# A change to a kernel

A Trainium2 kernel in Tile for eight cores. Each change is traced through the code before it is run; then its result is given, and at the end why.

## The inputs

From the reference program:

~~~python
kernel_name = 'mk_rec_standalone_d1_rec_r8_cb001e'
_drawn_inputs = setup_float32
def setup_float32(seed: int=0):
    np.random.seed(seed)
    _w = jnp.asarray
    def _rec_inputs():
        import jax
        import jax.numpy as jnp
        _rk = jax.random.key(0)
        r_inputs = -0.000849101 + 1.0004 * jax.random.normal(jax.random.fold_in(_rk, 1), (512, 39, 16), jnp.float32)
        return r_inputs
    r_inputs = _rec_inputs()
    def _L0_rec_setup():
        import jax, jax.numpy as jnp
        import numpy as np
        B, F0, D = (256, 39, 16)
        LAYER_SIZES = [128, 128, 128]
        key = jax.random.key(0)
        ks = jax.random.split(key, 1 + 2 * len(LAYER_SIZES))
        inputs = jax.random.normal(ks[0], (B, F0, D), dtype=jnp.float32)
        out = {'inputs': inputs}
        field_nums = [F0]
        for i, size in enumerate(LAYER_SIZES):
            fk = field_nums[-1]
            fan_in = F0 * fk
            scale = np.sqrt(2.0 / (fan_in + size)).astype(np.float32)
            out[f'w{i}'] = jax.random.normal(ks[1 + 2 * i], (F0, fk, size), dtype=jnp.float32) * scale
            out[f'b{i}'] = jnp.zeros((size,), dtype=jnp.float32)
            field_nums.append(size // 2)
        return out
    _L0_rec_all = _L0_rec_setup()
    _L0_rec_in = {k: v for k, v in _L0_rec_all.items() if k in ('w0', 'w1', 'w2', 'b0', 'b1', 'b2')}
    del _L0_rec_all
    return {'r_inputs': r_inputs, 'L0_rec_w0': _L0_rec_in['w0'], 'L0_rec_w1': _L0_rec_in['w1'], 'L0_rec_w2': _L0_rec_in['w2'], 'L0_rec_b0': _L0_rec_in['b0'], 'L0_rec_b1': _L0_rec_in['b1'], 'L0_rec_b2': _L0_rec_in['b2']}
def setup_float32(seed=0):
    import zlib
    import numpy as np
    out = dict(_drawn_inputs(seed))
    spreads = {'L0_rec_b0': (0.0, 0.1), 'L0_rec_b1': (0.0, 0.1), 'L0_rec_b2': (0.0, 0.1)}
    factors = {}
    for name, (base, spread) in spreads.items():
        noise = np.random.default_rng([zlib.crc32(name.encode()), seed]).standard_normal(out[name].shape)
        drawn = base * np.exp(spread * noise) if base else spread * noise
        out[name] = jnp.asarray(drawn.astype(out[name].dtype))
    for name, factor in factors.items():
        out[name] = (out[name] * factor).astype(out[name].dtype)
    return out
def setup_inputs():
    return {k: jnp.asarray(v).astype(jnp.bfloat16) for k, v in setup_float32(0).items()}
~~~

## The kernel

This version passes the check below.

~~~python
from contextlib import ExitStack
import concourse.bass as bass
import ml_dtypes
import numpy as np
from concourse import mybir
BF = mybir.dt.bfloat16
F32 = mybir.dt.float32
ALU = mybir.AluOpType
ACTF = mybir.ActivationFunctionType
AX = mybir.AxisListType
EQ = ALU.is_equal
BLOC = 64
NC = 4
NB = BLOC // NC
N = NB * 16
H = BLOC // 2
FIELDS = [list(range(a, a + 15, 2)) for a in (0, 1, 16, 17)] + [list(range(31, 39))]
XA, XB, XP, GG = 0, 2, 7, 9
def input_shard_spec():
    return {"r_inputs": (("core_a", "core_b", "hbm"), None, None)}
def tables():
    tab = np.zeros((49, 11, 128), np.float32)
    spare = [(i, list(range(i, 7))[a:a + 2]) for i in range(7) for a in range(0, 7 - i, 2)]
    for kl in range(16):
        i, js = spare[kl]
        for h8 in range(8):
            p = 8 * kl + h8
            for g in range(2):
                tab[2 * kl + g, XA + g, p] = 1
                if h8:
                    tab[2 * kl + g, XP + g, p] = 1
                elif g < len(js):
                    j = js[g]
                    tab[32 + j, XP + g, p] = 1
                    tab[7 * i + j, GG + g, p] = 1
                    tab[7 * j + i, GG + g, p] = 1
            for t in range(5):
                tab[FIELDS[t][h8] if t < 4 or h8 else 32 + i, XB + t, p] = 1
    return tab.astype(ml_dtypes.bfloat16)
def kernel(tc, ins, outs):
    nc = tc.nc
    x, out = ins["r_inputs"], outs[0]
    w0, w1, w2 = ins["L0_rec_w0"], ins["L0_rec_w1"], ins["L0_rec_w2"]
    bs = [ins["L0_rec_b0"], ins["L0_rec_b1"], ins["L0_rec_b2"]]
    tab_d = nc.inline_tensor(tables())
    with tc.sbuf_pool(name="c", bufs=1) as cp, tc.sbuf_pool(name="zp", bufs=6) as zp, \
            tc.tile_pool(name="dr", bufs=1, space=bass.MemoryType.DRAM) as dr, \
            tc.tile_pool(name="pz", bufs=3, space=bass.MemoryType.PSUM) as pz, \
            tc.tile_pool(name="pb", bufs=4, space=bass.MemoryType.PSUM) as pb, \
            tc.tile_pool(name="ps", bufs=1, space=bass.MemoryType.PSUM) as ps, \
            tc.manual_schedule():
        xA = cp.tile([128, NB, 16], BF, name="xA")
        x0 = cp.tile([39, BLOC, 16], BF, name="x0")
        tab = cp.tile([128, 9, 128], BF, name="tab")
        gg = cp.tile([49, 2, 128], BF, name="gg")
        spr = cp.tile([128, 4, 16, 8], BF, name="spr")
        xs = dr.tile([39, H * 16], BF, name="xs")
        w0s = cp.tile([128, 5, 2, 128], BF, name="w0s")
        wT = cp.tile([128, 4, 128], BF, name="wT")
        w0c = cp.tile([49, 128], BF, name="w0c")
        w4 = cp.tile([128, 2, 128], BF, name="w4")
        bb = cp.tile([128, 3], BF, name="bb")
        bias = cp.tile([128, 3], F32, name="bias")
        wl = [cp.tile([128, 5, 4, 128], BF, name=f"wl{i}") for i in range(2)]
        xb = cp.tile([128, 2, 5, 2 * N], BF, name="xb")
        xa = cp.tile([128, 2, 2, 2 * N], BF, name="xa")
        xp = cp.tile([128, 2, 2, 2 * N], BF, name="xp")
        r = [cp.tile([128, BLOC, 16], BF, name=f"r{i}") for i in range(3)]
        xk = [cp.tile([128, 2, 4, 2 * N], BF, name=f"xk{i}") for i in range(2)]
        S = [cp.tile([128, BLOC], BF, name=f"S{i}") for i in range(3)]
        one = cp.tile([128, 1], BF, name="one")
        ident = cp.tile([128, 128], BF, name="ident")
        idm = cp.tile([128, 16, 8], BF, name="idm")
        mask = cp.tile([128, 1], F32, name="mask")
        pre = cp.tile([1, 1], BF, name="pre")
        x0f = x0[:].rearrange("p b d -> p (b d)")
        idmf = idm[:].rearrange("p k h -> p (k h)")
        def cols(c):
            return slice(c * N, (c + 1) * N)
        def at(tile, s, c):
            return tile[:, c // 2, s, (c % 2) * N:(c % 2 + 1) * N]
        def fields(w, t):
            f = FIELDS[t]
            return w[f[0]:f[-1] + 1:f[1] - f[0]]
        def ldx(eng, lo, hi):
            eng.dma_start(out=x0[:, lo:hi], in_=x[lo:hi].rearrange("b h d -> h b d"))
        def ldw0(eng, t):
            if t in (1, 3):
                eng.dma_start(out=w0s[:, t, 1], in_=fields(w0, t)[:, 1:32:2, :].rearrange("h k s -> k h s"))
            else:
                eng.dma_start(out=w0s[:, t].rearrange("p g s -> p (g s)"),
                              in_=fields(w0, t)[:, 0:32, :].rearrange("h (k g) s -> k h (g s)", g=2))
        def ldwT(eng, i):
            if i < 2:
                eng.dma_start(out=wT[:, i], in_=w0[1:32:2, 16 * i:16 * i + 15:2, :])
            else:
                eng.dma_start(out=wT[:, i], in_=w0[i - 2:32:2, 31:39, :])
        def ldw(eng, i, t):
            eng.dma_start(out=wl[i][:, t].rearrange("p g s -> p (g s)"),
                          in_=fields((w1, w2)[i], t).rearrange("h (k g) s -> k h (g s)", g=4))
        def zero_fill(eng, t):
            eng.memset(t.bitcast(F32), 0.0)
        def ldbias(eng, i):
            eng.dma_start(out=bb[:, i:i + 1], in_=bs[i][:].rearrange("(s o) -> s o", o=1))
        nc.vector.memset(one[:], 1.0)
        zero_fill(nc.gpsimd, xA[:].rearrange("p b d -> p (b d)"))
        zero_fill(nc.vector, tab[:, 0:5].rearrange("p u m -> p (u m)"))
        zero_fill(nc.gpsimd, tab[:, 5:9].rearrange("p u m -> p (u m)"))
        nc.sync.dma_start(out=xA[0:39], in_=x[0:NB].rearrange("b h d -> h b d"))
        nc.sync.dma_start(out=tab[0:39], in_=tab_d[0:39, 0:9])
        ldx(nc.sync, NB, H)
        ldw0(nc.sync, 0)
        ldw0(nc.sync, 2)
        nc.sync.dma_start(out=xs[:].rearrange("h (b d) -> h b d", d=16), in_=x[H:].rearrange("b h d -> h b d"))
        nc.sync.dma_start(out=gg[:], in_=tab_d[:, GG:GG + 2])
        ldw0(nc.sync, 1)
        ldw0(nc.sync, 3)
        ldbias(nc.sync, 0)
        ldwT(nc.gpsimd, 0)
        ldwT(nc.gpsimd, 1)
        ldw0(nc.gpsimd, 4)
        ldwT(nc.gpsimd, 2)
        ldwT(nc.gpsimd, 3)
        nc.gpsimd.dma_start(out=w0c[:], in_=w0[32:39, 32:39, :])
        nc.gpsimd.affine_select(out=ident[:], in_=one[:].to_broadcast([128, 128]), pattern=[[-1, 128]], base=0,
                                channel_multiplier=1, compare_op=EQ, fill=0.0)
        nc.gpsimd.tensor_copy(idm[:], ident[:].rearrange("p (k h) -> p k h", h=8))
        nc.gpsimd.memset(idm[:, :, 0], 0.0)
        nc.gpsimd.affine_select(out=spr[:], in_=one[:].rearrange("p (a b c) -> p a b c", b=1, c=1).to_broadcast([128, 4, 16, 8]),
                                pattern=[[-1, 4], [-4, 16], [0, 8]], base=0, channel_multiplier=1, compare_op=EQ, fill=0.0)
        nc.vector.memset(S[0][0:64], 0.0)
        nc.vector.memset(S[1][0:64], 0.0)
        nc.scalar.activation(pre[:], one[0:1, :], ACTF.Relu)
        def busy(n):
            pw = ps.tile([128, 512], F32, name="s")
            for _ in range(n):
                nc.tensor.matmul(pw[:], one[:].to_broadcast([128, 128]), one[:].to_broadcast([128, 512]), start=True, stop=True)
        busy(6)
        def rep(us, q, dst, copy):
            w = q.stop - q.start
            p = pb.tile([128, 512], F32, name="pb")
            for i, u in enumerate(us):
                nc.tensor.matmul(p[:, i * w:(i + 1) * w], tab[0:39 if q.start else 128, u],
                                 x0f[:, q] if q.start else xA[:].rearrange("p b d -> p (b d)"), start=True, stop=True)
            copy(dst, p[:, 0:len(us) * w] if len(us) == 1 else p[:].rearrange("p (u n) -> p u n", u=len(us)))
        act, dve = nc.scalar.copy, nc.vector.tensor_copy
        def rep_xa(c, copy):
            rep((XA, XA + 1), cols(c), at(xa, slice(0, 2), c), copy)
        def rep_xb(c, t, copy):
            rep((XB + t, XB + t + 2), cols(c), at(xb, slice(t, t + 3, 2), c), copy)
        def rep_xp(c, copy):
            rep((XP, XP + 1), cols(c), at(xp, slice(0, 2), c), copy)
        def rep_x4(c, copy):
            rep((XB + 4,), cols(c), at(xb, 4, c), copy)
        def half(c):
            return slice((c % 2) * N, (c % 2 + 1) * N)
        def mult(eng, dst, a, b):
            eng.tensor_tensor(dst, a, b, op=ALU.mult)
        def prod0(p, q, part, eng):
            n = q.stop - q.start
            b, a, e = xb[:, p, :, q], xa[:, p, :, q], xp[:, p, :, q]
            zt = zp.tile([128, 2, 2, n] if part == 0 else [128, 2, n], BF, name=f"z{min(part, 1)}_{n}")
            if part == 0:
                mult(eng, zt[:], b[:, 0:3:2].unsqueeze(2).to_broadcast([128, 2, 2, n]), a.unsqueeze(1).to_broadcast([128, 2, 2, n]))
                return [(w0s[:, 2 * i, g], zt[:, i, g]) for i in range(2) for g in range(2)]
            if part == 1:
                mult(eng, zt[:], b[:, 1:4:2], a[:, 1:2].to_broadcast([128, 2, n]))
                return [(w0s[:, 2 * i + 1, 1], zt[:, i]) for i in range(2)]
            mult(eng, zt[:], b[:, 4:5].to_broadcast([128, 2, n]), e)
            return [(w4[:, g], zt[:, g]) for g in range(2)]
        def prod(li, p, q, g0, ng, eng=None):
            n = q.stop - q.start
            t = slice(0, 4) if eng is None else slice(4, 5)
            nt = t.stop - t.start
            zt = zp.tile([128, ng, nt, n], BF, name=f"zt{ng}_{nt}_{n}")
            mult(eng or nc.vector, zt[:], xb[:, p, t, q].unsqueeze(1).to_broadcast([128, ng, nt, n]),
                 xk[li - 1][:, p, g0:g0 + ng, q].unsqueeze(2).to_broadcast([128, ng, nt, n]))
            return [(wl[li - 1][:, t.start + u, g0 + g], zt[:, g, u]) for g in range(ng) for u in range(nt)]
        def mm(z, pairs, first=False, last=False):
            for i, (w, m) in enumerate(pairs):
                nc.tensor.matmul(z, w, m, start=first and i == 0, stop=last and i == len(pairs) - 1)
        def relu(z, li, c, n=1):
            nc.scalar.activation(r[li][:, c * NB:(c + n) * NB].rearrange("p b d -> p (b d)"), z, ACTF.Relu, bias=bias[:, li:li + 1])
        def spread(li, c, n=1):
            rf = r[li][:].rearrange("p b d -> p (b d)")
            q = half(c) if n == 1 else slice(0, 2 * N)
            for g in range(4):
                nc.sync.dma_start(out=xk[li][:, c // 2, g, q], in_=rf[g:64:4, c * N:(c + n) * N].unsqueeze(1).to_broadcast([16, 8, n * N]))
        def zero():
            return pz.tile([128, 2 * N], F32, name="z")
        def dsum(li, c, n=1):
            lo = 64 if li < 2 else 0
            q = slice(c * NB, (c + n) * NB)
            with nc.allow_low_precision("f32 sum of 16, rounded once to the output type"):
                nc.vector.tensor_reduce(S[li][lo:128, q], r[li][lo:128, q], AX.X, ALU.add)
        def asums(n):
            for _ in range(n):
                li, b = sums.pop(0)
                lo = 64 if li < 2 else 0
                with nc.allow_low_precision("f32 sum of 16, rounded once to the output type"):
                    nc.scalar.activation(r[li][lo:, b], r[li][lo:, b], ACTF.Relu, accum_out=S[li][lo:, b:b + 1])
        def drop_spare(i):
            nc.scalar.activation(wl[i][:, 4], wl[i][:, 4], ACTF.Copy, scale=mask[:])
        sums = [(0, b) for b in range(32, 64)] + [(1, b) for b in range(32)]
        h = slice(2 * N, 4 * N)
        def fold():
            p4 = ps.tile([128, 512], F32, name="s")
            nc.tensor.matmul(p4[:, 0:256], idmf, w0s[:, 4].rearrange("p g s -> p (g s)"), start=True, stop=False)
            nc.tensor.matmul(p4[:, 0:256], idmf, wT[:, 2:4].rearrange("p g s -> p (g s)"), start=False, stop=False)
            for g in range(2):
                nc.tensor.matmul(p4[:, 128 * g:128 * g + 128], gg[:, g], w0c[:], start=False, stop=g == 1)
            act(w4[:].rearrange("p g s -> p (g s)"), p4[:, 0:256])
        def spread_pe(c, i, copy):
            p = pb.tile([128, 512], F32, name="pb")
            for g in range(2):
                nc.tensor.matmul(p[:, g * N:(g + 1) * N], spr[:, 2 * i + g].rearrange("p k h -> p (k h)"),
                                 r[0][:, c * NB:(c + 1) * NB].rearrange("p b d -> p (b d)"), start=True, stop=True)
            copy(xk[0][:, c // 2, 2 * i:2 * i + 2, half(c)], p[:].rearrange("p (u n) -> p u n", u=2))
        rep_xa(0, dve)
        rep_xb(0, 0, act)
        nc.vector.tensor_tensor(w0s[:, 0:3:2, 1], w0s[:, 0:3:2, 1], wT[:, 0:2], op=ALU.add)
        rep_xb(0, 1, act)
        rep_xp(0, act)
        rep_x4(0, act)
        lo, hi, both = half(0), half(1), slice(0, 2 * N)
        a0 = prod0(0, lo, 0, nc.vector)
        a1 = prod0(0, lo, 1, nc.vector)
        a2 = prod0(0, lo, 2, nc.vector)
        rep_xa(1, dve)
        fold()
        rep_xb(1, 0, act)
        z0 = zero()
        mm(z0[:, lo], a0, first=True)
        mm(z0[:, lo], a1)
        nc.gpsimd.tensor_copy(bias[:, 0:1], bb[:, 0:1])
        mm(z0[:, lo], a2, last=True)
        relu(z0[:, lo], 0, 0)
        b0 = prod0(0, hi, 0, nc.vector)
        rep_xb(1, 1, act)
        rep_xp(1, act)
        rep_x4(1, act)
        nc.sync.dma_start(out=xa[:, 1].rearrange("p g n -> p (g n)"), in_=xs[0:32].rearrange("(k g) n -> k (g n)", g=2).unsqueeze(1).to_broadcast([16, 8, 4 * N]))
        nc.sync.dma_start(out=x0f[:, 2 * N:], in_=xs[:])
        for a in range(2):
            nc.sync.dma_start(out=xb[:, 1, 2 * a:2 * a + 2].rearrange("p g n -> p (g n)"), in_=xs[16 * a:16 * a + 16].rearrange("(h q) n -> h (q n)", q=2).unsqueeze(0).to_broadcast([16, 8, 4 * N]))
        for t in range(5):
            ldw(nc.gpsimd, 0, t)
        ldbias(nc.sync, 1)
        ldbias(nc.sync, 2)
        with nc.allow_low_precision("0/1"):
            nc.vector.tensor_reduce(mask[:], idmf, AX.X, ALU.max)
        b1 = prod0(0, hi, 1, nc.vector)
        b2 = prod0(0, hi, 2, nc.vector)
        z1 = zero()
        mm(z1[:, hi], b0, first=True)
        spread_pe(0, 0, act)
        mm(z1[:, hi], b1)
        spread_pe(0, 1, dve)
        mm(z1[:, hi], b2, last=True)
        relu(z1[:, hi], 0, 1)
        cd = [(XP, xp[:, 1, 0]), (XP + 1, xp[:, 1, 1]), (XB + 4, xb[:, 1, 4])]
        h = slice(2 * N, 4 * N)
        spread(0, 1)
        for u, dst in cd:
            rep((u,), h, dst, act)
        c0 = prod0(1, both, 0, nc.vector)
        c1 = prod0(1, both, 1, nc.gpsimd)
        zC = zero()
        mm(zC[:], c0, first=True)
        drop_spare(0)
        nc.gpsimd.tensor_copy(bias[:, 1:3], bb[:, 1:3])
        e4 = prod(1, 0, lo, 0, 4, nc.gpsimd)
        e = [prod(1, 0, lo, 0, 1)]
        c2 = prod0(1, both, 2, nc.vector)
        e.append(prod(1, 0, lo, 1, 1))
        zA = zero()
        mm(zA[:, lo], e[0], first=True)
        mm(zC[:], c2)
        mm(zC[:], c1, last=True)
        relu(zC[:], 0, 2, 2)
        spread(0, 2, 2)
        mm(zA[:, lo], e[1])
        e = prod(1, 0, lo, 2, 2)
        mm(zA[:, lo], e)
        mm(zA[:, lo], e4, last=True)
        relu(zA[:, lo], 1, 0)
        for t in range(3):
            ldw(nc.sync, 1, t)
        asums(9)
        zB = zero()
        e = prod(1, 0, hi, 0, 2)
        mm(zB[:, hi], e, first=True)
        e = prod(1, 0, hi, 2, 2)
        e4 = prod(1, 0, hi, 0, 4, nc.gpsimd)
        mm(zB[:, hi], e)
        mm(zB[:, hi], e4, last=True)
        dsum(0, 0, 2)
        relu(zB[:, hi], 1, 1)
        spread(1, 0, 2)
        for t in range(3, 5):
            ldw(nc.sync, 1, t)
        asums(24)
        sizes = (64, 32, 32)
        mine = [cp.tile([k, 128], BF, name=f"mine{i}") for i, k in enumerate(sizes)]
        every = [cp.tile([k, 8, 128], BF, name=f"every{i}") for i, k in enumerate(sizes)]
        orow = out[:, :].rearrange("(r b) s -> b r s", r=8)
        stack = ExitStack()
        def send(cc, i, tp, b0, n, c0):
            act(mine[i][:], tp[0:n, 0:128])
            sem = cc.sems[i]
            inc = cc.remote_dma_broadcast_einops(every[i][:], mine[i][:], remote_sem=sem, repeat="R p f -> S p R f")
            cc.wait_inc(sem, inc, acquire=[every[i][:]])
            nc.sync.dma_start(out=orow[b0:b0 + n, :, c0:c0 + 128], in_=every[i][:])
        def flip(li, b0, n, tp, c0):
            lo = 64 if li < 2 else 0
            nc.tensor.matmul(tp[0:n, c0:c0 + 128 - lo], S[li][:, b0:b0 + n], ident[:, lo:128], start=True, stop=True)
        def layer(li, p):
            z = zero()
            for g in range(4):
                e = prod(li, p, both, g, 1)
                mm(z[:], e, first=g == 0)
                if g % 2:
                    e4 = prod(li, p, both, g - 1, 2, nc.gpsimd)
                    if g == 1:
                        mm(z[:], e4)
            return z, e4
        z, e4 = layer(1, 1)
        mm(z[:], e4, last=True)
        relu(z[:], 1, 2, 2)
        spread(1, 2, 2)
        drop_spare(1)
        asums(20)
        z, e4 = layer(2, 0)
        dsum(1, 2, 2)
        mm(z[:], e4, last=True)
        relu(z[:], 2, 0, 2)
        asums(len(sums))
        z = zero()
        e = [prod(2, 1, both, g, 1) for g in range(2)]
        dsum(2, 0, 2)
        e += [prod(2, 1, both, g, 1) for g in (2, 3)]
        e4 = [prod(2, 1, both, g, 2, nc.gpsimd) for g in (0, 2)]
        mm(z[:], e[0], first=True)
        mm(z[:], e[1])
        mm(z[:], e4[0])
        mm(z[:], e[2])
        cc = stack.enter_context(tc.collective(replica_groups=[list(range(8))], shared_outs=[e[:] for e in every], sems=3))
        tp = ps.tile([128, 512], F32, name="s")
        flip(0, 0, 64, tp, 0)
        flip(1, 0, 64, tp, 64)
        send(cc, 0, tp, 0, 64, 0)
        mm(z[:], e4[1])
        tp = ps.tile([128, 512], F32, name="s")
        flip(2, 0, 32, tp, 0)
        send(cc, 1, tp, 0, 32, 128)
        mm(z[:], e[3], last=True)
        for c, q in ((2, lo), (3, hi)):
            relu(z[:, q], 2, c)
            dsum(2, c)
        tp = ps.tile([128, 512], F32, name="s")
        flip(2, 32, 32, tp, 0)
        send(cc, 2, tp, 32, 32, 128)
        stack.close()
~~~

## The check

Each version is built for the chip and then run in the instruction-level simulator with its race detector on. The run must end, and the outputs must be finite and agree with the reference within bounds. A version can fail by a data race, a semaphore race, a deadlock, NaN or inf, wrong values, a read of memory that it has not written, or a refusal by the build. The simulator fills memory that was never written with NaN and refuses most reads of bytes that still belong to an earlier tile. Tile gives a tile its slot at its first write; tiles of one tag take their slots in the order in which the code first writes them, while other ready work may be reordered; a deadlock over slots is found when the kernel is built.

## Change 1, to the kernel above

~~~diff
--- before.py
+++ after.py
@@ -106,6 +106,8 @@
         zero_fill(nc.gpsimd, xA[:].rearrange("p b d -> p (b d)"))
         zero_fill(nc.vector, tab[:, 0:5].rearrange("p u m -> p (u m)"))
         zero_fill(nc.gpsimd, tab[:, 5:9].rearrange("p u m -> p (u m)"))
+        nc.gpsimd.affine_select(out=ident[:], in_=one[:].to_broadcast([128, 128]), pattern=[[-1, 128]], base=0,
+                                channel_multiplier=1, compare_op=EQ, fill=0.0)
         nc.sync.dma_start(out=xA[0:39], in_=x[0:NB].rearrange("b h d -> h b d"))
         nc.sync.dma_start(out=tab[0:39], in_=tab_d[0:39, 0:9])
         ldx(nc.sync, NB, H)
@@ -119,18 +121,19 @@
         ldwT(nc.gpsimd, 0)
         ldwT(nc.gpsimd, 1)
         ldw0(nc.gpsimd, 4)
+        nc.gpsimd.dma_start(out=w0c[:], in_=w0[32:39, 32:39, :])
         ldwT(nc.gpsimd, 2)
         ldwT(nc.gpsimd, 3)
-        nc.gpsimd.dma_start(out=w0c[:], in_=w0[32:39, 32:39, :])
-        nc.gpsimd.affine_select(out=ident[:], in_=one[:].to_broadcast([128, 128]), pattern=[[-1, 128]], base=0,
-                                channel_multiplier=1, compare_op=EQ, fill=0.0)
-        nc.gpsimd.tensor_copy(idm[:], ident[:].rearrange("p (k h) -> p k h", h=8))
-        nc.gpsimd.memset(idm[:, :, 0], 0.0)
-        nc.gpsimd.affine_select(out=spr[:], in_=one[:].rearrange("p (a b c) -> p a b c", b=1, c=1).to_broadcast([128, 4, 16, 8]),
-                                pattern=[[-1, 4], [-4, 16], [0, 8]], base=0, channel_multiplier=1, compare_op=EQ, fill=0.0)
+        for t in range(5):
+            ldw(nc.gpsimd, 0, t)
         nc.vector.memset(S[0][0:64], 0.0)
         nc.vector.memset(S[1][0:64], 0.0)
         nc.scalar.activation(pre[:], one[0:1, :], ACTF.Relu)
+        nc.scalar.copy(spr[:], ident[:].rearrange("p (k g) -> p g k", g=4)[:, :, 0:16].unsqueeze(3).to_broadcast([128, 4, 16, 8]))
+        nc.vector.tensor_copy(idm[:, :, 1:8], ident[:].rearrange("p (k h) -> p k h", h=8)[:, :, 1:8])
+        nc.vector.memset(idm[:, :, 0], 0.0)
+        with nc.allow_low_precision("0/1"):
+            nc.vector.tensor_reduce(mask[:], idmf, AX.X, ALU.max)
         def busy(n):
             pw = ps.tile([128, 512], F32, name="s")
             for _ in range(n):
@@ -176,33 +179,30 @@
             mult(eng or nc.vector, zt[:], xb[:, p, t, q].unsqueeze(1).to_broadcast([128, ng, nt, n]),
                  xk[li - 1][:, p, g0:g0 + ng, q].unsqueeze(2).to_broadcast([128, ng, nt, n]))
             return [(wl[li - 1][:, t.start + u, g0 + g], zt[:, g, u]) for g in range(ng) for u in range(nt)]
-        def mm(z, pairs, first=False, last=False):
+        def mm(z, pairs, first=False, last=False, q=slice(0, None)):
             for i, (w, m) in enumerate(pairs):
-                nc.tensor.matmul(z, w, m, start=first and i == 0, stop=last and i == len(pairs) - 1)
+                nc.tensor.matmul(z, w, m[:, q], start=first and i == 0, stop=last and i == len(pairs) - 1)
         def relu(z, li, c, n=1):
-            nc.scalar.activation(r[li][:, c * NB:(c + n) * NB].rearrange("p b d -> p (b d)"), z, ACTF.Relu, bias=bias[:, li:li + 1])
+            nc.scalar.activation(r[li][:, c * NB:(c + n) * NB].rearrange("p b d -> p (b d)"), z[:], ACTF.Relu, bias=bias[:, li:li + 1])
         def spread(li, c, n=1):
             rf = r[li][:].rearrange("p b d -> p (b d)")
             q = half(c) if n == 1 else slice(0, 2 * N)
             for g in range(4):
                 nc.sync.dma_start(out=xk[li][:, c // 2, g, q], in_=rf[g:64:4, c * N:(c + n) * N].unsqueeze(1).to_broadcast([16, 8, n * N]))
         def zero():
-            return pz.tile([128, 2 * N], F32, name="z")
+            return pz.tile([128, N], F32, name="z")
         def dsum(li, c, n=1):
             lo = 64 if li < 2 else 0
             q = slice(c * NB, (c + n) * NB)
             with nc.allow_low_precision("f32 sum of 16, rounded once to the output type"):
                 nc.vector.tensor_reduce(S[li][lo:128, q], r[li][lo:128, q], AX.X, ALU.add)
-        def asums(n):
-            for _ in range(n):
-                li, b = sums.pop(0)
-                lo = 64 if li < 2 else 0
-                with nc.allow_low_precision("f32 sum of 16, rounded once to the output type"):
-                    nc.scalar.activation(r[li][lo:, b], r[li][lo:, b], ACTF.Relu, accum_out=S[li][lo:, b:b + 1])
+        def asum(li, b):
+            lo = 64 if li < 2 else 0
+            with nc.allow_low_precision("f32 sum of 16, rounded once to the output type"):
+                nc.scalar.activation(r[li][lo:, b], r[li][lo:, b], ACTF.Relu, accum_out=S[li][lo:, b:b + 1])
         def drop_spare(i):
             nc.scalar.activation(wl[i][:, 4], wl[i][:, 4], ACTF.Copy, scale=mask[:])
-        sums = [(0, b) for b in range(32, 64)] + [(1, b) for b in range(32)]
-        h = slice(2 * N, 4 * N)
+        sums = [(0, b) for b in range(32, 64)] + [(1, b) for b in range(16)] + [(2, b) for b in range(16)]
         def fold():
             p4 = ps.tile([128, 512], F32, name="s")
             nc.tensor.matmul(p4[:, 0:256], idmf, w0s[:, 4].rearrange("p g s -> p (g s)"), start=True, stop=False)
@@ -230,81 +230,74 @@
         fold()
         rep_xb(1, 0, act)
         z0 = zero()
-        mm(z0[:, lo], a0, first=True)
-        mm(z0[:, lo], a1)
-        nc.gpsimd.tensor_copy(bias[:, 0:1], bb[:, 0:1])
-        mm(z0[:, lo], a2, last=True)
-        relu(z0[:, lo], 0, 0)
+        nc.vector.tensor_copy(bias[:, 0:1], bb[:, 0:1])
+        for e, last in ((a0, False), (a1, False), (a2, True)):
+            mm(z0[:], e, first=e is a0, last=last)
+        relu(z0, 0, 0)
         b0 = prod0(0, hi, 0, nc.vector)
         rep_xb(1, 1, act)
-        rep_xp(1, act)
-        rep_x4(1, act)
+        spread_pe(0, 0, act)
+        spread_pe(0, 1, act)
         nc.sync.dma_start(out=xa[:, 1].rearrange("p g n -> p (g n)"), in_=xs[0:32].rearrange("(k g) n -> k (g n)", g=2).unsqueeze(1).to_broadcast([16, 8, 4 * N]))
         nc.sync.dma_start(out=x0f[:, 2 * N:], in_=xs[:])
         for a in range(2):
             nc.sync.dma_start(out=xb[:, 1, 2 * a:2 * a + 2].rearrange("p g n -> p (g n)"), in_=xs[16 * a:16 * a + 16].rearrange("(h q) n -> h (q n)", q=2).unsqueeze(0).to_broadcast([16, 8, 4 * N]))
-        for t in range(5):
-            ldw(nc.gpsimd, 0, t)
         ldbias(nc.sync, 1)
         ldbias(nc.sync, 2)
-        with nc.allow_low_precision("0/1"):
-            nc.vector.tensor_reduce(mask[:], idmf, AX.X, ALU.max)
+        for t in range(5):
+            ldw(nc.sync, 1, t)
+        z1 = zero()
+        mm(z1[:], b0, first=True)
         b1 = prod0(0, hi, 1, nc.vector)
+        rep_xp(1, act)
+        rep_x4(1, act)
+        mm(z1[:], b1)
+        e = [prod(1, 0, lo, g, 1) for g in range(2)]
+        e4 = prod(1, 0, lo, 0, 4, nc.gpsimd)
         b2 = prod0(0, hi, 2, nc.vector)
-        z1 = zero()
-        mm(z1[:, hi], b0, first=True)
-        spread_pe(0, 0, act)
-        mm(z1[:, hi], b1)
-        spread_pe(0, 1, dve)
-        mm(z1[:, hi], b2, last=True)
-        relu(z1[:, hi], 0, 1)
+        e += [prod(1, 0, lo, g, 1) for g in (2, 3)]
+        zA = zero()
+        mm(zA[:], e[0], first=True)
         cd = [(XP, xp[:, 1, 0]), (XP + 1, xp[:, 1, 1]), (XB + 4, xb[:, 1, 4])]
         h = slice(2 * N, 4 * N)
+        rep((cd[0][0],), h, cd[0][1], act)
+        mm(zA[:], e[1])
+        mm(z1[:], b2, last=True)
+        relu(z1, 0, 1)
         spread(0, 1)
-        for u, dst in cd:
+        for u, dst in cd[1:]:
             rep((u,), h, dst, act)
+        drop_spare(0)
+        nc.vector.tensor_copy(bias[:, 1:3], bb[:, 1:3])
         c0 = prod0(1, both, 0, nc.vector)
         c1 = prod0(1, both, 1, nc.gpsimd)
-        zC = zero()
-        mm(zC[:], c0, first=True)
-        drop_spare(0)
-        nc.gpsimd.tensor_copy(bias[:, 1:3], bb[:, 1:3])
-        e4 = prod(1, 0, lo, 0, 4, nc.gpsimd)
-        e = [prod(1, 0, lo, 0, 1)]
         c2 = prod0(1, both, 2, nc.vector)
-        e.append(prod(1, 0, lo, 1, 1))
-        zA = zero()
-        mm(zA[:, lo], e[0], first=True)
-        mm(zC[:], c2)
-        mm(zC[:], c1, last=True)
-        relu(zC[:], 0, 2, 2)
-        spread(0, 2, 2)
-        mm(zA[:, lo], e[1])
-        e = prod(1, 0, lo, 2, 2)
-        mm(zA[:, lo], e)
-        mm(zA[:, lo], e4, last=True)
-        relu(zA[:, lo], 1, 0)
-        for t in range(3):
-            ldw(nc.sync, 1, t)
-        asums(9)
-        zB = zero()
-        e = prod(1, 0, hi, 0, 2)
-        mm(zB[:, hi], e, first=True)
-        e = prod(1, 0, hi, 2, 2)
-        e4 = prod(1, 0, hi, 0, 4, nc.gpsimd)
-        mm(zB[:, hi], e)
-        mm(zB[:, hi], e4, last=True)
-        dsum(0, 0, 2)
-        relu(zB[:, hi], 1, 1)
-        spread(1, 0, 2)
-        for t in range(3, 5):
-            ldw(nc.sync, 1, t)
-        asums(24)
-        sizes = (64, 32, 32)
+        mm(zA[:], e[2])
+        mm(zA[:], e[3])
+        z2 = zero()
+        mm(z2[:], c0, first=True, q=lo)
+        mm(zA[:], e4, last=True)
+        relu(zA, 1, 0)
+        mm(z2[:], c2, q=lo)
+        mm(z2[:], c1, last=True, q=lo)
+        relu(z2, 0, 2)
+        spread(0, 2)
+        z3 = zero()
+        mm(z3[:], c0, first=True, q=hi)
+        mm(z3[:], c2, q=hi)
+        mm(z3[:], c1, last=True, q=hi)
+        relu(z3, 0, 3)
+        spread(0, 3)
+        dsum(0, 0)
+        dsum(0, 1)
+        drop_spare(1)
+        sizes = (64, 48, 16)
         mine = [cp.tile([k, 128], BF, name=f"mine{i}") for i, k in enumerate(sizes)]
         every = [cp.tile([k, 8, 128], BF, name=f"every{i}") for i, k in enumerate(sizes)]
         orow = out[:, :].rearrange("(r b) s -> b r s", r=8)
         stack = ExitStack()
+        re = cp.tile([128, NB, 16], BF, name="re")
+        Se = cp.tile([128, 16], BF, name="Se")
         def send(cc, i, tp, b0, n, c0):
             act(mine[i][:], tp[0:n, 0:128])
             sem = cc.sems[i]
@@ -314,50 +307,39 @@
         def flip(li, b0, n, tp, c0):
             lo = 64 if li < 2 else 0
             nc.tensor.matmul(tp[0:n, c0:c0 + 128 - lo], S[li][:, b0:b0 + n], ident[:, lo:128], start=True, stop=True)
-        def layer(li, p):
+        seq = [(1, 1), (1, 2), (1, 3), (2, 0), (2, 1), (2, 2), (2, 3)]
+        for n, (li, c) in enumerate(seq):
             z = zero()
-            for g in range(4):
-                e = prod(li, p, both, g, 1)
-                mm(z[:], e, first=g == 0)
-                if g % 2:
-                    e4 = prod(li, p, both, g - 1, 2, nc.gpsimd)
-                    if g == 1:
-                        mm(z[:], e4)
-            return z, e4
-        z, e4 = layer(1, 1)
-        mm(z[:], e4, last=True)
-        relu(z[:], 1, 2, 2)
-        spread(1, 2, 2)
-        drop_spare(1)
-        asums(20)
-        z, e4 = layer(2, 0)
-        dsum(1, 2, 2)
-        mm(z[:], e4, last=True)
-        relu(z[:], 2, 0, 2)
-        asums(len(sums))
-        z = zero()
-        e = [prod(2, 1, both, g, 1) for g in range(2)]
-        dsum(2, 0, 2)
-        e += [prod(2, 1, both, g, 1) for g in (2, 3)]
-        e4 = [prod(2, 1, both, g, 2, nc.gpsimd) for g in (0, 2)]
-        mm(z[:], e[0], first=True)
-        mm(z[:], e[1])
-        mm(z[:], e4[0])
-        mm(z[:], e[2])
-        cc = stack.enter_context(tc.collective(replica_groups=[list(range(8))], shared_outs=[e[:] for e in every], sems=3))
+            w = prod(li, c // 2, half(c), 0, 4, nc.gpsimd)
+            e = [prod(li, c // 2, half(c), g, 2) for g in (0, 2)]
+            if n == 6:
+                dsum(2, 2)
+                cc = stack.enter_context(tc.collective(replica_groups=[list(range(8))], shared_outs=[e[:] for e in every], sems=3))
+            elif n and n != 4:
+                dsum(*seq[n - 1])
+            mm(z[:], e[0], first=True)
+            if n == 6:
+                tp = ps.tile([128, 512], F32, name="s")
+                flip(0, 0, 64, tp, 0)
+                flip(1, 0, 64, tp, 64)
+                send(cc, 0, tp, 0, 64, 0)
+            mm(z[:], e[1])
+            if n == 6:
+                tp = ps.tile([128, 512], F32, name="s")
+                flip(2, 0, 48, tp, 0)
+                send(cc, 1, tp, 0, 48, 128)
+            mm(z[:], w, last=True)
+            if n < 6:
+                relu(z, li, c)
+            if li == 1 and c % 2:
+                spread(1, c - 1, 2)
+            for _ in range(11):
+                if sums:
+                    asum(*sums.pop(0))
+        nc.vector.tensor_scalar(re[:].rearrange("p b d -> p (b d)"), z[:], bias[:, 2:3], 0.0, op0=ALU.add, op1=ALU.max)
+        with nc.allow_low_precision("f32 sum of 16, rounded once to the output type"):
+            nc.vector.tensor_reduce(Se[:], re[:], AX.X, ALU.add)
         tp = ps.tile([128, 512], F32, name="s")
-        flip(0, 0, 64, tp, 0)
-        flip(1, 0, 64, tp, 64)
-        send(cc, 0, tp, 0, 64, 0)
-        mm(z[:], e4[1])
-        tp = ps.tile([128, 512], F32, name="s")
-        flip(2, 0, 32, tp, 0)
-        send(cc, 1, tp, 0, 32, 128)
-        mm(z[:], e[3], last=True)
-        for c, q in ((2, lo), (3, hi)):
-            relu(z[:, q], 2, c)
-            dsum(2, c)
-        tp = ps.tile([128, 512], F32, name="s")
-        flip(2, 32, 32, tp, 0)
-        send(cc, 2, tp, 32, 32, 128)
+        nc.tensor.matmul(tp[0:16, 0:128], Se[:], ident[:], start=True, stop=True)
+        send(cc, 2, tp, 48, 16, 128)
         stack.close()
~~~

### Trace

1. Hunks, in order.
 (a) The `ident` affine_select moves ahead of the loads on gpsimd.
 (b) The `w0c` load moves up and the five `ldw(nc.gpsimd, 0, t)` come early. `spr` is now a ScalarE copy of `ident`; `idm` and `mask` are built on VectorE.
 (c) `mm` gains `q`, `relu` takes a tile, tag "z" shrinks to [128, 256] F32, `asums` becomes `asum`, and `sums` is redrawn.
 (d) The middle is reordered: z0, z1, zA, z2, z3. Bias copies move to VectorE, spreads of layer 0 become per chunk, and `ldw(nc.sync, 1, t)` comes early.
 (e) Send sizes become (64, 48, 16), and `re` and `Se` are added.
 (f) Layers 1 and 2 become a seven-trip loop over `seq`. The last chunk goes through `tensor_scalar`, `re` and `Se`.

2. Is `spr` the same table? The old select gave 1 where p - g - 4k = 0. The new view "p (k g) -> p g k" with g=4 holds ident[p, 4k+g], cut to k < 16 and repeated over h by a zero step. The value is 1 exactly at p = 4k+g, so it is the same table. The operand has three free dims, which fits the 4-D operand form, and a bf16 SBUF-to-SBUF copy is legal on ScalarE. `ident` is written by gpsimd earlier in the code, from `one`, which the first VectorE memset writes. The bytes have a writer before the read.

3. `idm`: columns 1:8 are copied from `ident` and column 0 is set by `memset(idm[:, :, 0], 0.0)`, so all 128 columns are written before `tensor_reduce(mask[:], idmf, ...)`. The mask is 0 where p % 8 == 0 and 1 elsewhere, under an `allow_low_precision` block. `fold` reads the same `idmf`. No byte is left out.

4. Early weights: the `wl[0]` loads have no earlier reader or writer. `drop_spare(0)` rewrites `wl[0][:, 4]`; its first matmul reader is `mm(zA[:], e4, last=True)`, printed after it. The earlier `e[0..3]` matmuls read only columns 0 to 3. `drop_spare(1)` precedes the loop, whose first use of `wl[1]` is at n=3. Both orders are right.

5. Bias: `bias[:, 0:1]` is copied before `relu(z0, 0, 0)`, and `bias[:, 1:3]` before `relu(zA, 1, 0)`. Their `bb` columns come from `ldbias` 0, 1 and 2, all issued earlier on sync. The last `tensor_scalar` uses `bias[:, 2:3]`, which has been written.

6. Could the engine orders of the middle form a cycle?
 TensorE: xb(1,1), two `spread_pe`, z1·b0, xp(1), x4(1), z1·b1, zA·e0, rep cd0, zA·e1, z1·b2.
 VectorE: b0, b1, e0, e1, b2, e2, e3.
 ScalarE: relu z0, the xb(1,1) copy, two spread copies, xp and x4 copies, cd0 copy, relu z1.
 - b0 needs the xa(1) and xb(1,0) copies; both are earlier.
 - e0 needs `xk[0][:, 0, 0, lo]`, filled by `spread_pe(0, 0, act)`, which reads r[0] chunk 0 after relu z0.
 - b2 needs the xp and x4 copies of chunk 1, whose matmuls wait for z1·b0 in queue order.
 Every wait points backwards in printed order, so no cycle forms.

7. Slots of tag "z", three buffers: z0, z1 and zA fill them. z2 is first written after relu z0 and takes that slot. z3 needs z1's slot, and relu(z1) is printed before z2's first matmul. n=0 needs zA's slot, released by `relu(zA, 1, 0)` before z3. Trip 1 takes z2's slot, trip 2 z3's, and trip 6 waits for trip 3's relu. All closed.
 Do half-bank tiles share a bank, so that a start clears another group's bits? PSUM tiles are padded to one bank, so the interleaved z1/zA and zA/z2 groups lie in different banks. Pools "pz" 3, "pb" 4 and "ps" 1 make 8 banks.

8. Tags of zp, six buffers: z1_256 holds a1, a2, b1, b2 and zt1_4_256 holds four tiles. zt4_1_256 holds e4 plus seven; its seventh tile waits for the matmuls of `e4`, which are earlier. zt2_4_256 holds 14, two per trip, so trip 3 waits for trip 0's matmuls. No later instruction is waited on. The large tags zt1_4_512 and zt2_1_512 vanish, so space falls.

9. Split of c0, c1, c2: each is built over 512 columns, and `m[:, q]` takes 0:256 for z2 and 256:512 for z3. Each zt view is [128, 512], so the slice is [128, 256], matching z. Relu writes chunks 2 and 3 of r[0]. Then `spread(0, 2)` fills `xk[0][:, 1, g, lo]` from columns 2N:3N, and `spread(0, 3)` fills hi. Indices agree.

10. Loop trips. n=0, (1,1): reads `xk[0][:, 0, :, hi]`, filled by `spread(0, 1)`. Relu writes r[1] chunk 1, then `spread(1, 0, 2)` reads chunks 0 and 1, chunk 0 having come from zA. n=2, (1,3): relu, then `spread(1, 2, 2)`. n=3, (2,0): reads `xk[1][:, 0]`, filled at n=0. n=5, (2,2): reads `xk[1][:, 1, :, lo]`, filled at n=2. n=6: hi, also filled. No unwritten read.

11. Sums: 32 + 16 + 16 = 64 entries, 11 a trip: 11, 22, 33, 44, 55, 64. The list is empty after n=5. Entries 0 to 31 are layer 0 samples 32..63, written by z2 and z3 before the loop. Entries 32 to 47 are r[1] chunk 0, from zA. Entries 48 to 63 are r[2] chunk 0, first reached at n=4, after relu at n=3. The DVE sums give (0,0), (0,1), then (1,1), (1,2), (1,3), (2,1), (2,2) at n = 1, 2, 3, 5, 6. The skipped n=4 is (2,0), which entries 48 to 63 cover. Layer 2 chunk 3 comes by `Se`. Each sample is summed once.

12. The in-place `asum` writes rows 64: of r[0] and r[1], while `spread` reads rows below 64, so the partitions are disjoint. For layer 2 no spread exists. Does `flip(1, 0, 64, ...)` see a complete S[1]? Rows 0:64 are zeroed early, and the rest is finished by n=4. `flip(2, 0, 48, ...)` reads S[2] columns 0:48, the last from `dsum(2, 2)`, printed before it. Columns 48:64 of S[2] are never written and never read.

13. Tail: `tensor_scalar` takes one PSUM input and an SBUF F32 scalar, and writes bf16 to SBUF; the Trainium skill limits VectorE to one PSUM tensor input, which holds. `re` is [128, 16, 16], flattened to 256, equal to z. `Se` is [128, 16], fully written under low precision. The matmul output is [16, 128]. The sends cover rows 0:64 of columns 0:128, then rows 0:48 and 48:64 of columns 128:256, which is the whole output. `mine` and `every` sizes match 64, 48 and 16.

14. Tag "s" at n=6: the second tp waits for `act(mine[0])` and the third for `act(mine[1])`, both earlier on ScalarE. The collective opens after the last gpsimd product. `e` in `[e[:] for e in every]` is local to the comprehension, so the later `mm(z[:], e[1])` still uses the products. Whether the broadcast builder limits a 48-partition operand is not shown; 48 divides by 16 for the DMA split.

15. Weighing: no fault was found. The riskiest new access is the read of S[2] columns 0:48 in the third flip, closed by the sum count in step 11. The residual risk is builder rules on the 48-row broadcast. The forecast is a pass.

Verdict before the run: it passes the check (chance of passing: 86 in 100).

### Result

The version passed the check.

## Why change 1 passed

A near version read memory that it had not written, or went out of bounds:

~~~text
concourse.bass_interp.WorkerFailure: Worker process crashed during simulation: 1 (exit code 1), 2 (exit code 1), 3 (exit code 1), 4 (exit code 1), 5 (exit code 1), 6 (exit code 1), 7 (exit code 1), 8 (exit code 1)
Worker 1 raised RuntimeError: Attempt to read data for sbuf tensor S2_138 (id: 29) accessed memory that's partially uninitialized
(The other workers' errors are in this exception's `raised`, and on stderr.)
~~~

From that version to this one (the hunks that bear on the fault; 5 others are left out):

~~~diff
--- before.py
+++ after.py
@@ -337,5 +334,5 @@
             if li == 1 and c % 2:
                 spread(1, c - 1, 2)
-            for _ in range(10):
+            for _ in range(11):
                 if sums:
                     asum(*sums.pop(0))
~~~

The easiest place to break was `flip(2, 0, 48, tp, 0)` in trip n=6. It reads columns 0:48 of `S[2]`, and columns 0:16 come only from `asum`, because `elif n and n != 4` skips `dsum(2, 0)`.

`sums` has 32 + 16 + 16 = 64 entries, and each trip pops its batch at its end, after that trip's flips. With `range(11)` the list is empty after n=5 (55, then the last 9), so all sixteen columns have a writer before the flip. Columns 16:32 come from `dsum` at n=5, and 32:48 from `dsum(2, 2)` at n=6.

The near version had `range(10)`: 60 entries after n=5. The last four, (2, 12) to (2, 15), came at the end of n=6, behind the flip. The message names tensor `S2_138` as "partially uninitialized", which fits. The columns are inferred, since the message does not name the reader.

The rule comes from the check and message: a read of memory not written, by a plain matmul like the flip's, is refused. Tile follows dependencies in the code's order, so a write printed later cannot serve an earlier read. The other five differing hunks are not printed; the note above the diff leaves them out as not bearing on the fault, so the count for the near version takes its `sums` and its flips to be as in this version.

The trace in hindsight. Steps 11 and 12 decided it: the running count 11, 22, 33, 44, 55, 64 with "The list is empty after n=5", and the check of columns 0:48 of `S[2]` before the third flip. Step 15 named that same read as the riskiest, and the near version failed on that tensor.

Step 14 left open whether the builder takes a 48-partition broadcast operand; the pass settles that for the build and simulator only, not for a chip.

To carry over. When per-sample work is drained from a list in fixed batches per loop trip, count the entries done before the first reader, and note whether the batch stands before or after that reader within the trip.
